# A change to a kernel

A Trainium2 kernel in Tile for eight cores. Each change is traced through the code before it is run; then its result is given, and at the end why.

## The inputs

From the reference program:

~~~python
kernel_name = 'mk_conv_preact_d2_conv_nhwc32_4b165c'
def setup_float32(seed: int = 0):
    np.random.seed(seed)
    _w = jnp.asarray
    def _rec_inputs():
        import jax
        import jax.numpy as jnp
        _gk = jax.random.key(0)
        x = -0.0002928 + 1 * jax.random.normal(jax.random.fold_in(_gk, 1), (16, 256, 32, 32), jnp.float32)
        return x
    x = _rec_inputs()
    def _L0_conv_setup():
        import jax, jax.numpy as jnp
        import numpy as np
        B, C, W, H = (16, 256, 32, 32)
        HEADS = 4
        key = jax.random.key(0)
        ks = jax.random.split(key, 9)
        d = C // HEADS
        return {'x': jax.random.normal(ks[0], (B, C, W, H), jnp.float32), 'Wq': jax.random.normal(ks[1], (C, C), jnp.float32) * 0.05, 'bq': jax.random.normal(ks[2], (C,), jnp.float32) * 0.05, 'Wk': jax.random.normal(ks[3], (C, C), jnp.float32) * 0.05, 'bk': jax.random.normal(ks[4], (C,), jnp.float32) * 0.05, 'Wv': jax.random.normal(ks[5], (C, C), jnp.float32) * 0.05, 'bv': jax.random.normal(ks[6], (C,), jnp.float32) * 0.05, 'rel_h': jax.random.normal(ks[7], (1, HEADS, d, 1, H), jnp.float32), 'rel_w': jax.random.normal(ks[8], (1, HEADS, d, W, 1), jnp.float32)}
    _L0_conv_all = _L0_conv_setup()
    _L0_conv_in = {k: v for k, v in _L0_conv_all.items() if k in ('Wq', 'bq', 'Wk', 'bk', 'Wv', 'bv', 'rel_h', 'rel_w', )}
    del _L0_conv_all
    def _L1_conv_setup():
        import jax, jax.numpy as jnp
        import numpy as np
        B, C, W, H = (16, 256, 32, 32)
        HEADS = 4
        key = jax.random.key(0)
        ks = jax.random.split(key, 9)
        d = C // HEADS
        return {'x': jax.random.normal(ks[0], (B, C, W, H), jnp.float32), 'Wq': jax.random.normal(ks[1], (C, C), jnp.float32) * 0.05, 'bq': jax.random.normal(ks[2], (C,), jnp.float32) * 0.05, 'Wk': jax.random.normal(ks[3], (C, C), jnp.float32) * 0.05, 'bk': jax.random.normal(ks[4], (C,), jnp.float32) * 0.05, 'Wv': jax.random.normal(ks[5], (C, C), jnp.float32) * 0.05, 'bv': jax.random.normal(ks[6], (C,), jnp.float32) * 0.05, 'rel_h': jax.random.normal(ks[7], (1, HEADS, d, 1, H), jnp.float32), 'rel_w': jax.random.normal(ks[8], (1, HEADS, d, W, 1), jnp.float32)}
    _L1_conv_all = _L1_conv_setup()
    _L1_conv_in = {k: v for k, v in _L1_conv_all.items() if k in ('Wq', 'bq', 'Wk', 'bk', 'Wv', 'bv', 'rel_h', 'rel_w', )}
    del _L1_conv_all
    return {
        "x": x,
        "L0_conv_Wq": _L0_conv_in["Wq"],
        "L0_conv_bq": _L0_conv_in["bq"],
        "L0_conv_Wk": _L0_conv_in["Wk"],
        "L0_conv_bk": _L0_conv_in["bk"],
        "L0_conv_Wv": _L0_conv_in["Wv"],
        "L0_conv_bv": _L0_conv_in["bv"],
        "L0_conv_rel_h": _L0_conv_in["rel_h"],
        "L0_conv_rel_w": _L0_conv_in["rel_w"],
        "L1_conv_Wq": _L1_conv_in["Wq"],
        "L1_conv_bq": _L1_conv_in["bq"],
        "L1_conv_Wk": _L1_conv_in["Wk"],
        "L1_conv_bk": _L1_conv_in["bk"],
        "L1_conv_Wv": _L1_conv_in["Wv"],
        "L1_conv_bv": _L1_conv_in["bv"],
        "L1_conv_rel_h": _L1_conv_in["rel_h"],
        "L1_conv_rel_w": _L1_conv_in["rel_w"],
    }
def setup_inputs():
    return {k: jnp.asarray(v).astype(jnp.bfloat16) for k, v in setup_float32(0).items()}
~~~

## The kernel

This version passes the check below.

~~~python
import concourse.bass as bass
import concourse.tile as tile
from concourse import mybir
from concourse.libnrt import PhysicalAddress, get_dma_mask_from_physical, logical_to_physical_core_id
BF = mybir.dt.bfloat16
F32 = mybir.dt.float32
I32 = mybir.dt.int32
ALU = mybir.AluOpType
AF = mybir.ActivationFunctionType
AX = mybir.AxisListType
ET = mybir.EngineType
NB = 2
HEADS, D = 4, 64
N = 1024
CT = 2
GROUPS = 16
PARTS = ((0, 512), (512, 256), (768, 256))
N_ARMS = 256
EPS = 1e-5
RECIP_LO, RECIP_HI = 1e-34, 1e25
WV_NORM = 100.0
CHECKS = 16 * 8 + 4
LNAMES = ("L0_conv_", "L1_conv_")
def input_shard_spec():
    return {"x": (("core_a", "core_b", "hbm"), None, None, None)}
class Net:
    def __init__(self, tc, ins, outs, fast, tag):
        self.tc, self.nc, self.ins, self.outs = tc, tc.nc, ins, outs
        self.fast, self.tag = fast, tag
        self.xh, self.vt, self.x1, self.zt, self.pt, self.ot, self.av = {}, {}, {}, {}, {}, {}, {}
        self.outt, self.ab, self.sq, self.gtmp = {}, {}, {}, {}
    def pools(self, stack):
        tc, t = self.tc, self.tag
        e = stack.enter_context
        self.const = e(tc.tile_pool(name=t + "const", bufs=1))
        self.work = e(tc.tile_pool(name=t + "work", bufs=2))
        PS = bass.MemoryType.PSUM
        self.ps_s = e(tc.tile_pool(name=t + "pss", bufs=2, space=PS))
        self.ps_av = e(tc.tile_pool(name=t + "psav", bufs=2, space=PS))
        self.ps_m = e(tc.tile_pool(name=t + "psm", bufs=2, space=PS))
    def load(self):
        nc, ins, cp = self.nc, self.ins, self.const
        self.x = [cp.tile([128, CT, N], BF, name=f"x{b}") for b in range(NB)]
        xin = ins["x"].rearrange("b (k p) w h -> b p k (w h)", p=128)
        nc.sync.dma_start(out=self.x[0][:, 0, :], in_=xin[0, :, 0, :])
        nc.scalar.dma_start(out=self.x[0][:, 1, 0:512], in_=xin[0, :, 1, 0:512])
        nc.sync.dma_start(out=self.x[0][:, 1, 512:N], in_=xin[0, :, 1, 512:N])
        nc.scalar.preload_act_table_set("natural_log_exp_and_others")
        self.wn = {(l, w): cp.tile([128, CT, 256], BF, name=f"wn{l}{w}") for l in range(2) for w in "qkv"}
        self.bqk16 = cp.tile([128, 2, HEADS], BF, name="bqk16")
        self.bv16 = cp.tile([128, 2, CT], BF, name="bv16")
        self.b0 = cp.tile([96, 2, D], BF, name="b0")
        self.rh = cp.tile([64, 2, HEADS, 32], BF, name="rh")
        self.rw = cp.tile([64, 2, HEADS, 32], BF, name="rw")
        def weight(l, w, q):
            q.dma_start(out=self.wn[l, w][:], in_=ins[LNAMES[l] + "W" + w].rearrange("(k p) c -> p k c", p=128))
        def rels(l, q):
            q.dma_start(out=self.rh[:, l], in_=ins[LNAMES[l] + "rel_h"].rearrange("a e d b h -> d (a e) (b h)"))
            q.dma_start(out=self.rw[:, l], in_=ins[LNAMES[l] + "rel_w"].rearrange("a e d w b -> d (a e) (w b)"))
        def biases(l, q):
            L = LNAMES[l]
            with nc.allow_non_contiguous_dma(reason="bias columns"):
                q.dma_start(out=self.bqk16[0:64, l], in_=ins[L + "bq"].rearrange("(e d) -> d e", d=D))
                q.dma_start(out=self.bqk16[64:128, l], in_=ins[L + "bk"].rearrange("(e d) -> d e", d=D))
                q.dma_start(out=self.bv16[:, l], in_=ins[L + "bv"].rearrange("(k p) -> p k", p=128))
        weight(0, "q", nc.sync)
        weight(0, "k", nc.sync)
        weight(0, "v", nc.sync)
        rels(0, nc.sync)
        for i, w in enumerate("qk"):
            nc.sync.dma_start(out=self.b0[64:96, i], in_=ins[LNAMES[0] + "b" + w][0:D].unsqueeze(0).to_broadcast([32, D]))
        nc.sync.dma_start(out=self.x[1][:], in_=xin[1])
        for l in range(2):
            biases(l, nc.sync)
        rels(1, nc.sync)
        for w in "qkv":
            weight(1, w, nc.sync)
        self.busy = cp.tile([128, 512], BF, name="busy")
        self.ident = cp.tile([128, 128], BF, name="ident")
        self.ones = cp.tile([128, 128], F32, name="ones")
        self.ones16 = cp.tile([128, 128], BF, name="ones16")
        self.eps = cp.tile([128, 1], F32, name="eps")
        self.zero = cp.tile([128, GROUPS], F32, name="zero")
        self.half = cp.tile([128, GROUPS], F32, name="half")
        nc.gpsimd.memset(self.half[:], -0.5)
        nc.vector.memset(self.busy[:], 0.0)
        nc.vector.memset(self.ident[:], 0.0)
        nc.gpsimd.affine_select(out=self.ident[:], in_=self.ident[:], compare_op=ALU.not_equal, fill=1.0,
                                base=0, pattern=[[-1, 128]], channel_multiplier=1)
        nc.vector.memset(self.ones16[:], 1.0)
        nc.vector.memset(self.ones[:], 1.0)
        nc.vector.memset(self.eps[:], EPS)
        nc.vector.memset(self.zero[:], 0.0)
        self.bqk = [cp.tile([128, HEADS], F32, name=f"bqk{l}") for l in range(2)]
        self.bv = [cp.tile([128, CT], F32, name=f"bv{l}") for l in range(2)]
        self.R = cp.tile([128, CHECKS], F32, name="recips")
        self.wz = [cp.tile([128, CT, HEADS, 128], BF, name=f"wz{l}") for l in range(2)]
        self.wv = [cp.tile([128, CT, 256], BF, name=f"wv{l}") for l in range(2)]
        self.y = [[cp.tile([128, 32, 32], BF, name=f"y{l}{h}") for h in range(HEADS)] for l in range(2)]
        self.st = {}
    def bias_casts(self, l):
        nc = self.nc
        nc.gpsimd.tensor_copy(self.bqk[l][:], self.bqk16[:, l])
        nc.gpsimd.tensor_copy(self.bv[l][:], self.bv16[:, l])
    def first_head(self):
        nc, cp, wk, x = self.nc, self.const, self.work, self.x[0]
        self.onehot = cp.tile([96, 32], BF, name="onehot")
        oneg = cp.tile([128, GROUPS], F32, name="oneg")
        gmean = cp.tile([128, 4, GROUPS, 2], F32, name="gmean")
        eye32 = cp.tile([32, 32], F32, name="eye32")
        with nc.allow_low_precision("one-hot"):
            nc.vector.tensor_reduce(self.onehot[:], self.ident[0:96].rearrange("p (a h) -> p h a", a=4), axis=AX.X,
                                    op=ALU.add)
        nc.vector.tensor_reduce(oneg[:], self.ident[:].rearrange("p (a g t) -> p g a t", a=4, t=2), axis=AX.XY,
                                op=ALU.add)
        nc.vector.tensor_scalar(gmean[:], oneg[:].unsqueeze(1).unsqueeze(3).to_broadcast([128, 4, GROUPS, 2]),
                                1.0 / (2 * 32 * 256), None, op0=ALU.mult)
        nc.vector.tensor_copy(eye32[:], self.ident[0:32, 0:32])
        hot = cp.tile([64, 4, 32], BF, name="hot")
        nc.vector.tensor_copy(hot[:], self.onehot[0:64].unsqueeze(1).to_broadcast([64, 4, 32]))
        sums = self.ps_av.tile([128, 2, 32], F32, name="tsums", tag="av")
        s = wk.tile([128, 2], F32, name="tsum", tag="tsum")
        def add_up(i, src, k, cs=range(8)):
            for c in cs:
                nc.tensor.matmul(sums[:, i], src[:, c * 128:(c + 1) * 128], self.ones16[:, 0:32],
                                 start=i == 0 and k == 0 and c == 0, stop=k == CT - 1 and c == 7,
                                 skip_group_check=True)
        sq = [wk.tile([128, N], BF, name=f"sqb{k}", tag=f"sqb{k}", bufs=1) for k in range(CT)]
        for c in (slice(0, 512), slice(512, 768)):
            nc.scalar.activation(sq[0][:, c], x[:, 0, c], AF.Square)
        for k, c in ((0, slice(768, N)), (1, slice(0, 512)), (1, slice(512, N))):
            nc.vector.tensor_tensor(sq[k][:, c], x[:, k, c], x[:, k, c], op=ALU.mult)
        early = self.ps_av.tile([128, 512], F32, name="early", tag="av")
        def warm(ps, *widths):
            for n in widths:
                nc.tensor.matmul(ps[:, 0:n], self.busy[:, 0:128], self.busy[:, 0:n], start=True, stop=True)
        warm(early, 512, 512, 512, 512, 256)
        add_up(0, x[:, 0], 0)
        warm(early, 512)
        add_up(0, x[:, 1], 1, range(4))
        add_up(1, sq[0], 0, (6, 7, 0, 1, 2, 3))
        add_up(0, x[:, 1], 1, range(4, 8))
        add_up(1, sq[1], 1, range(4))
        add_up(1, sq[0], 0, (4, 5))
        add_up(1, sq[1], 1, range(4, 8))
        nc.vector.tensor_copy(s[:], sums[:, :, 0])
        self.wtrans(0, "q", "s", (0,))
        self.wtrans(0, "k", "v", (0,))
        cps = self.ps_av.tile([128, 2], F32, name="cps", tag="av")
        nc.tensor.matmul(cps[:], gmean[:].rearrange("p a g t -> p (a g t)"), s[:], start=True, stop=True)
        (vevac,) = self.wtrans(0, "v", "s", (0,), True)
        wsp = self.ps_av.tile([64, 128], F32, name="wsp", tag="av")
        for k in range(CT):
            nc.tensor.matmul(wsp[:], self.ones16[:, 0:64], self.wz[0][:, k, 0, :], start=k == 0, stop=k == CT - 1)
        ztile = [self.ps_s.tile([128, 512], F32, name=f"zps0{hf}", tag="s") for hf in range(2)]
        zps = [ztile[hf][:] for hf in range(2)]
        wvt = self.ps_m.tile([64, 128], F32, name="wvt", tag="m")
        wvp = wvt[:]
        for hf in range(2):
            c = slice(hf * 512, hf * 512 + 512)
            for k in range(CT):
                nc.tensor.matmul(zps[hf], self.wz[0][:, k, 0, :], x[:, k, c], start=k == 0, stop=False)
        co = wk.tile([128, 8], F32, name="co", tag="co")
        nc.scalar.activation(co[:, 1:2], cps[:, 0:1], AF.Square)
        nc.vector.scalar_tensor_tensor(co[:, 2:3], cps[:, 1:2], co[:, 1:2], self.zero[:, 0:1], op0=ALU.subtract,
                                       op1=ALU.max)
        vevac()
        nmean = wk.tile([128, 1], F32, name="nmean", tag="nmean")
        nc.vector.tensor_scalar(nmean[:], cps[:, 0:1], -1.0, None, op0=ALU.mult)
        wsb = wk.tile([64, 128], F32, name="wsb", tag="wsb")
        fold = wk.tile([96, 128], BF, name="fold", tag="fold")
        nc.vector.tensor_scalar(wsb[:], wsp[:], nmean[0:64], None, op0=ALU.mult)
        nc.vector.tensor_copy(fold[0:64], wsb[:])
        for k in range(CT):
            nc.tensor.matmul(wvp, self.ones16[:, 0:64], self.wv[0][:, k, 0:128], start=k == 0, stop=k == CT - 1)
        vps = [self.ps_av.tile([128, 4, 128], F32, name=f"vps0{q}", tag="av") for q in range(2)]
        def raw_v(*js):
            for j in js:
                for k in range(CT):
                    nc.tensor.matmul(vps[j // 4][:, j % 4], x[:, k, j * 128:(j + 1) * 128], self.wv[0][:, k, 0:128],
                                     start=j % 4 == 0 and k == 0, stop=False, skip_group_check=True)
        raw_v(0)
        nc.vector.tensor_tensor(fold[32:64], wsb[32:64], fold[32:64], op=ALU.subtract)
        nc.scalar.activation(co[:, 3:4], co[:, 2:3], AF.Ln, bias=self.eps[:])
        nc.scalar.activation(co[:, 5:6], co[:, 3:4], AF.Exp, scale=-0.5)
        nc.scalar.activation(co[:, 4:5], co[:, 3:4], AF.Exp, scale=0.5)
        diag = wk.tile([32, 2, 32], F32, name="diag", tag="diag")
        nc.scalar.activation(diag[:, 0], eye32[:], AF.Copy, scale=co[0:32, 5:6])
        nc.scalar.activation(fold[64:96], self.b0[64:96].rearrange("p a d -> p (a d)"), AF.Copy, scale=co[64:96, 4:5])
        foldv = wk.tile([64, 128], BF, name="foldv", tag="foldv")
        nc.scalar.activation(foldv[:], wvp, AF.Copy, scale=nmean[0:64])
        nc.vector.tensor_tensor(co[:, 6:7], nmean[:], co[:, 5:6], op=ALU.mult)
        ab = [cp.tile([128, 32], F32, name=f"ab0{i}") for i in range(2)]
        rps = [self.ps_m.tile([128, 32], F32, name=f"rps{i}", tag="m")[:] for i in range(2)]
        nc.tensor.matmul(rps[0], self.ones[0:32], diag[:, 0], start=True, stop=True)
        nc.scalar.copy(ab[0][:], rps[0])
        nc.scalar.activation(diag[:, 1], eye32[:], AF.Copy, scale=co[0:32, 6:7])
        self.zt[0] = wk.tile([128, N], BF, name="z", tag="z", bufs=3)
        z = self.zt[0]
        yf = self.y[0][0][64:128].rearrange("p w h -> p (w h)")
        v3 = "p (w h) -> p w h"
        for hf in range(2):
            nc.tensor.matmul(zps[hf], fold[:], self.onehot[:].unsqueeze(1).to_broadcast([96, 16, 32]), start=False,
                             stop=True)
        nc.vector.scalar_tensor_tensor(foldv[32:64], wvp[32:64], nmean[32:64], foldv[32:64], op0=ALU.mult,
                                       op1=ALU.subtract)
        raw_v(1, 2)
        nc.tensor.matmul(rps[1], self.ones[0:32], diag[:, 1], start=True, stop=True)
        raw_v(3, 4, 5)
        def fold_v(q):
            nc.tensor.matmul(vps[q][:], hot[:].rearrange("p a h -> p (a h)"), foldv[:].unsqueeze(1).to_broadcast([64, 4, 128]), start=False, stop=True,
                             skip_group_check=True)
        for hf in range(2):
            c = slice(hf * 512, hf * 512 + 512)
            nc.vector.tensor_tensor(z[:, c].rearrange(v3, h=32), zps[hf].rearrange(v3, h=32),
                                    ab[0][:].unsqueeze(1).to_broadcast([128, 16, 32]), op=ALU.mult)
            if hf == 0:
                nc.scalar.copy(ab[1][:], rps[1])
            (nc.scalar.copy if hf == 0 else nc.vector.tensor_copy)(yf[:, c], z[0:64, c])
        self.more_v = [lambda: raw_v(6, 7), lambda: fold_v(0), lambda: fold_v(1)]
        self.first_v = [lambda q=q: nc.vector.tensor_scalar(
            self.vt[0][:, 4 * q:4 * q + 4, 0:2, 0:D], vps[q][:].rearrange("p j (e d) -> p j e d", d=D), co[:, 5:6], None,
            op0=ALU.mult) for q in range(2)]
        self.ab[0] = [ab[i][:].unsqueeze(1) for i in range(2)]
    def rel(self, l, h):
        shp = [64, 32, 32]
        self.nc.gpsimd.tensor_tensor(
            self.y[l][h][0:64], self.rh[:, l, h, :].unsqueeze(1).to_broadcast(shp),
            self.rw[:, l, h, :].unsqueeze(2).to_broadcast(shp), op=ALU.add)
    def wtrans(self, l, w, eng, kos=(0, 1), later=False):
        nc = self.nc
        evacs = []
        cp = nc.vector.tensor_copy if eng == "v" else nc.scalar.copy
        for ko in kos:
            ps = self.ps_m.tile([128, CT, 128], BF, name="wps", tag="m")
            for kc in range(CT):
                nc.tensor.transpose(ps[:, kc, :], self.wn[l, w][:, ko, kc * 128:(kc + 1) * 128], self.ident[:])
            if w == "v":
                dst, src = self.wv[l][:, :, ko * 128:(ko + 1) * 128], ps[:]
            else:
                o = 0 if w == "q" else 64
                dst, src = self.wz[l][:, :, 2 * ko:2 * ko + 2, o:o + 64], ps[:].rearrange("c k (e d) -> c k e d", d=D)
            evacs.append(lambda dst=dst, src=src: cp(dst, src))
            if not later:
                evacs.pop()()
        return evacs
    def gn_src(self, b, l):
        return self.x[b] if l == 0 else self.x1[b]
    def gn_square(self, b, l, k):
        x = self.gn_src(b, l)[:, k, :]
        sq = self.sq[b, k] = self.work.tile([128, N], F32, name="sq", tag="sq")
        self.nc.gpsimd.tensor_tensor(sq[:], x, x, op=ALU.mult)
    def gn_sums(self, b, l, k):
        nc, wk = self.nc, self.work
        x = self.gn_src(b, l)[:, k, :]
        if k == 0:
            self.st[b] = wk.tile([128, CT, 2, GROUPS], F32, name="st", tag="st")
        nc.vector.tensor_reduce(self.st[b][:, k, 0], x.rearrange("p (w g t) -> p g w t", g=GROUPS, t=2), axis=AX.XY,
                                op=ALU.add)
    def gn_squares(self, b, k):
        self.nc.vector.tensor_reduce(self.st[b][:, k, 1],
                                     self.sq[b, k][:].rearrange("p (w g t) -> p g w t", g=GROUPS, t=2), axis=AX.XY,
                                     op=ALU.add)
    def gn_both(self, b):
        pool, st = self.nc.gpsimd, self.st[b]
        both = self.work.tile([128, 2, GROUPS], F32, name="gboth", tag="gboth")
        self.both = [self.work.tile([128, 2, GROUPS], BF, name=f"gpair{i}", tag=f"gpair{i}") for i in range(2)]
        pool.tensor_tensor(both[:], st[:, 0], st[:, 1], op=ALU.add)
        pool.tensor_copy(self.both[0][:], both[:])
        pool.tensor_tensor(self.both[1][:], both[:], self.both[0][:], op=ALU.subtract)
    def gn_coef(self, b):
        nc, wk, st = self.nc, self.work, self.st[b]
        both = self.both
        ps = self.ps_m.tile([128, 2, GROUPS], F32, name="gnps", tag="m")
        for i in range(2):
            nc.tensor.matmul(ps[:], self.ones16[:], both[i][:], start=i == 0, stop=i == 1)
        m = wk.tile([128, 2, GROUPS], F32, name="gm", tag="gm")
        v = wk.tile([128, GROUPS], F32, name="gv", tag="gv")
        ab = wk.tile([128, 2, GROUPS], F32, name="gab", tag="gab")
        nc.vector.tensor_scalar(m[:], ps[:], 1.0 / (2 * 32 * 256), None, op0=ALU.mult)
        nc.vector.tensor_tensor(v[:], m[:, 0], m[:, 0], op=ALU.mult)
        nc.vector.tensor_tensor(v[:], m[:, 1], v[:], op=ALU.subtract)
        nc.vector.tensor_scalar(v[:], v[:], 0.0, EPS, op0=ALU.max, op1=ALU.add)
        self.gn = m, v, ab
    def gn_coef2(self, b):
        nc = self.nc
        m, v, ab = self.gn
        nc.gpsimd.tensor_tensor(ab[:, 0], v[:], self.half[:], op=ALU.pow)
        nc.gpsimd.tensor_tensor(ab[:, 1], m[:, 0], ab[:, 0], op=ALU.mult)
        nc.gpsimd.tensor_tensor(ab[:, 1], self.zero[:], ab[:, 1], op=ALU.subtract)
        self.ab[b] = [ab[:, i].unsqueeze(1).unsqueeze(3) for i in range(2)]
    def gn_apply(self, b, l, hf, parts=((0, 0), (0, 1), (1, 0), (1, 1)), sub=slice(0, 512)):
        nc, wk = self.nc, self.work
        x = self.gn_src(b, l)
        if hf == 0 and parts[0] == (0, 0) and sub.start == 0:
            self.xh[b] = wk.tile([128, CT, N], BF, name="xh", tag="xh", bufs=2)
        xh = self.xh[b]
        a, o = self.ab[b]
        if len(a.shape) == 4:
            view, shp = (lambda t: t.rearrange("p (w g t) -> p w g t", g=GROUPS, t=2)), [128, (sub.stop - sub.start) // 32, GROUPS, 2]
        else:
            view, shp = (lambda t: t.rearrange("p (w h) -> p w h", h=32)), [128, (sub.stop - sub.start) // 32, 32]
        c = slice(hf * 512 + sub.start, hf * 512 + sub.stop)
        for k, add in parts:
            e1 = nc.gpsimd if k else nc.vector
            if add:
                e1.tensor_tensor(view(xh[:, k, c]), view(self.gtmp[k][:, sub]), o.to_broadcast(shp), op=ALU.add)
            else:
                self.gtmp[k] = wk.tile([128, 512], F32, name="gtmp", tag=f"gtmp{k}", bufs=2)
                e1.tensor_tensor(view(self.gtmp[k][:, sub]), view(x[:, k, c]), a.to_broadcast(shp), op=ALU.mult)
    def projz(self, t, width=512):
        nc = self.nc
        b, l, h = self.unit(t)
        tiles = {}
        def step(half, c, k):
            if c == 0 and k == 0:
                if half == 0:
                    self.zt[t] = self.work.tile([128, N], BF, name="z", tag="z", bufs=3)
                tiles[half] = self.ps_m.tile([128, 512], F32, name="zps", tag="m")
            z, ps = self.zt[t], tiles[half]
            nc.tensor.matmul(ps[:, c:c + width], self.wz[l][:, k, h, :],
                             self.xh[b][:, k, half * 512 + c:half * 512 + c + width], start=k == 0, stop=k == CT - 1)
            if c + width == 512 and k == CT - 1:
                cols = slice(half * 512, half * 512 + 512)
                nc.vector.tensor_scalar(z[:, cols], ps[:], self.bqk[l][:, h:h + 1], None, op0=ALU.add)
                yf = self.y[l][h][64:128].rearrange("p w h -> p (w h)")
                nc.vector.tensor_copy(yf[:, cols], z[0:64, cols])
        return [lambda a=(half, c, k): step(*a) for half in range(2) for c in range(0, 512, width) for k in range(CT)]
    def value_tile(self, b):
        v = self.vt[b] = self.work.tile([128, 8, HEADS, D + 1], BF, name="vt", tag="vt", bufs=2)
        self.nc.gpsimd.memset(v[:, :, :, D:D + 1], 1.0)
    def projv(self, b, l):
        nc = self.nc
        tiles = {}
        def step(j):
            jp, i = j // 2, j % 2
            if j == 0:
                self.value_tile(b)
            if i == 0:
                tiles[jp] = self.ps_m.tile([128, 2, HEADS, D], F32, name="vps", tag="m")
            ps = tiles[jp]
            for k in range(CT):
                nc.tensor.matmul(ps[:, i].rearrange("p e d -> p (e d)"), self.xh[b][:, k, j * 128:(j + 1) * 128],
                                 self.wv[l][:, k, :], start=k == 0, stop=k == CT - 1)
            if i == 1:
                nc.vector.tensor_copy(self.vt[b][:, 2 * jp:2 * jp + 2, :, 0:D], ps[:])
        return [lambda j=j: step(j) for j in range(8)]
    def projv_pair(self, b, l, e0):
        nc = self.nc
        tiles = {}
        def step(j):
            q, i = j // 4, j % 4
            if i == 0:
                tiles[q] = self.ps_m.tile([128, 4, 2, D], F32, name="vps", tag="m")
            ps = tiles[q]
            for k in range(CT):
                nc.tensor.matmul(ps[:, i].rearrange("p e d -> p (e d)"), self.xh[b][:, k, j * 128:(j + 1) * 128],
                                 self.wv[l][:, k, e0 * D:e0 * D + 128], start=k == 0, stop=k == CT - 1)
            if i == 3:
                nc.vector.tensor_copy(self.vt[b][:, 4 * q:4 * q + 4, e0:e0 + 2, 0:D], ps[:])
        return [lambda j=j: step(j) for j in range(8)]
    def unit(self, t):
        b, l = ((0, 0), (1, 0), (0, 1), (1, 1))[t // 4]
        return b, l, t % 4
    def score(self, t, j):
        nc = self.nc
        b, l, h = self.unit(t)
        if j == 0:
            self.pt[t] = self.work.tile([128, 8, N], BF, name="pt", tag="pt", bufs=3)
        ps = self.ps_s.tile([128, N], F32, name="sps", tag="s")
        yf = self.y[l][h][:].rearrange("p w h -> p (w h)")
        for i in range(2):
            c = slice(i * 512, i * 512 + 512)
            nc.tensor.matmul(ps[:, c], self.zt[t][:, j * 128:(j + 1) * 128], yf[:, c], start=True, stop=True)
        nc.scalar.activation(self.pt[t][:, j], ps[:], AF.Exp)
    def score_last(self, t, s):
        nc = self.nc
        b, l, h = self.unit(t)
        if s == 0:
            self.pt[t] = self.work.tile([128, 8, N], BF, name="pt", tag="pt", bufs=3)
        part = (0, 0, 0, 0, 1, 1, 2, 2)[s]
        c0, w = PARTS[part]
        blocks = N // w
        j0 = (s - (0, 4, 6)[part]) * blocks
        ps = self.ps_s.tile([128, blocks, w], F32, name="sps", tag="s")
        q = self.y[l][h][:].rearrange("p w h -> p (w h)")[:, c0:c0 + w]
        for i in range(blocks):
            nc.tensor.matmul(ps[:, i], self.zt[t][:, (j0 + i) * 128:(j0 + i + 1) * 128], q, start=True, stop=True)
        step = blocks // 2 if s == 7 else blocks
        for i in range(0, blocks, step):
            nc.scalar.activation(self.pt[t][:, j0 + i:j0 + i + step, c0:c0 + w], ps[:, i:i + step], AF.Exp)
    def score_safe(self, t, m):
        nc, wk = self.nc, self.work
        b, l, h = self.unit(t)
        if m == 0:
            self.pt[t] = wk.tile([128, 8, N], BF, name="pt", tag="pt", bufs=3)
        ps = self.ps_s.tile([128, N], F32, name="sps", tag="s")
        yf = self.y[l][h][:].rearrange("p w h -> p (w h)")
        for i in range(2):
            nc.tensor.matmul(ps[:, i * 512:(i + 1) * 512], yf[:, m * 128:(m + 1) * 128],
                             self.zt[t][:, i * 512:(i + 1) * 512], start=True, stop=True)
        mx = wk.tile([128, 1], F32, name="mx", tag="mx")
        nc.vector.tensor_reduce(mx[:], ps[:], axis=AX.X, op=ALU.max)
        nc.vector.tensor_scalar(mx[:], mx[:], -1.0, None, op0=ALU.mult)
        pr = wk.tile([128, N], BF, name="pr", tag="pr")
        nc.scalar.activation(pr[:], ps[:], AF.Exp, bias=mx[:])
        for q in range(2):
            tp = self.ps_m.tile([128, 4, 128], BF, name="ptp", tag="m")
            for i in range(4):
                j = 4 * q + i
                nc.tensor.transpose(tp[:, i, :], pr[:, j * 128:(j + 1) * 128], self.ident[:])
            nc.vector.tensor_copy(self.pt[t][:, 4 * q:4 * q + 4, m * 128:(m + 1) * 128], tp[:])
    def attnv(self, t, m, js=range(8)):
        nc = self.nc
        b, l, h = self.unit(t)
        if m % 4 == 0 and js[0] == 0:
            self.av[t] = self.ps_av.tile([128, 4, D + 1], F32, name="av", tag="av")
        av = self.av[t]
        for j in js:
            nc.tensor.matmul(av[:, m % 4, :], self.pt[t][:, j, m * 128:(m + 1) * 128], self.vt[b][:, j, h, :],
                             start=j == 0 and (t > 0 or m in (0, 4)), stop=j == 7, skip_group_check=t == 0)
        if m % 4 == 3 and js[-1] == 7:
            self.normalize(t, m - 3, 4, av)
    def attnv_last(self, t, part, js):
        nc = self.nc
        b, l, h = self.unit(t)
        c0, w = PARTS[part]
        m0, n = c0 // 128, w // 128
        if js[0] == 0:
            self.av[t, part] = self.ps_av.tile([128, n, D + 1], F32, name="av", tag="av")
        av = self.av[t, part]
        for j in js:
            for i in range(n):
                m = m0 + i
                nc.tensor.matmul(av[:, i, :], self.pt[t][:, j, m * 128:(m + 1) * 128], self.vt[b][:, j, h, :],
                                 start=j == 0 and i == 0, stop=j == 7, skip_group_check=True)
        if js[-1] == 7:
            self.normalize(t, m0, n, av)
    def normalize(self, t, m0, n, av):
        nc = self.nc
        if t % 2 == 0 and m0 == 0:
            self.ot[t // 2] = self.work.tile([128, 8, 128], BF, name="o", tag="o", bufs=3)
        o = self.ot[t // 2]
        r = self.R[:, t * 8 + m0:t * 8 + m0 + n]
        nc.vector.reciprocal(r, av[:, :, D])
        c0 = (t % 2) * D
        nc.vector.tensor_tensor(o[:, m0:m0 + n, c0:c0 + D], av[:, :, 0:D], r.unsqueeze(2).to_broadcast([128, n, D]),
                                op=ALU.mult)
    def finish(self, t, half, rows=slice(0, 128), cols=None, split=False):
        cols = cols or slice(half * 512, half * 512 + 512)
        width = cols.stop - cols.start
        nc = self.nc
        b, l, h = self.unit(t)
        k = h // 2
        tiles = []
        def step(q):
            if q == 0:
                tiles.append(self.ps_m.tile([128, width], BF, name="fps", tag="m"))
            ps = tiles[0]
            for i in range(q * width // 256, (q + 1) * width // 256):
                nc.tensor.transpose(ps[0:rows.stop, i * 128:(i + 1) * 128],
                                    self.ot[t // 2][:, cols.start // 128 + i, 0:rows.stop], self.ident[:])
            if q == 1 and not split:
                evac()
        def evac():
            ps = tiles[0]
            if l == 0:
                if k == 0 and half == 0:
                    self.x1[b] = self.work.tile([128, CT, N], F32, name="x1", tag="x1", bufs=2)
                base, o = self.x[b], self.x1[b][:, k, cols]
            else:
                if half == 0 and rows.start == 0:
                    self.outt[b, k] = self.work.tile([128, N], BF, name="outt", tag="outt", bufs=4)
                base, o = self.x1[b], self.outt[b, k][rows, cols]
            nc.vector.scalar_tensor_tensor(o, ps[rows], self.bv[l][rows, k:k + 1], base[rows, k, cols], op0=ALU.add,
                                           op1=ALU.add)
        return [lambda q=q: step(q) for q in range(2)] + ([evac] if split else [])
    def value_norms(self):
        nc = self.nc
        for l in range(2):
            r = self.R[:, 128 + 2 * l:130 + 2 * l]
            nc.vector.tensor_reduce(r, self.wn[l, "v"][:], axis=AX.X, op=ALU.add, apply_absolute_value=True)
            nc.vector.tensor_scalar(r, r, RECIP_HI / WV_NORM, 1.0, op0=ALU.mult, op1=ALU.add)
    def count_good(self, i, lo, hi):
        nc, wk = self.nc, self.work
        eng = nc.gpsimd if i else nc.vector
        if i == 0:
            self.good = wk.tile([128, 1], BF, name="good", tag="good")
        g = wk.tile([128, hi - lo], BF, name="inwin", tag=f"inwin{i}")
        eng.tensor_scalar(g[:], self.R[:, lo:hi], RECIP_LO, None, op0=ALU.is_ge)
        if i:
            h = wk.tile([128, hi - lo], BF, name="below", tag="below")
            eng.tensor_scalar(h[:], self.R[:, lo:hi], RECIP_HI, None, op0=ALU.is_le)
            self.good2 = [g, h]
        else:
            eng.scalar_tensor_tensor(g[:], self.R[:, lo:hi], RECIP_HI, g[:], op0=ALU.is_le, op1=ALU.mult)
            with nc.allow_low_precision("counts up to 120"):
                eng.tensor_reduce(self.good[:], g[:], axis=AX.X, op=ALU.add)
FULL = slice(0, 128)
def schedule(net, ship, flag, done):
    fill = {}
    def at(t, j, f):
        fill.setdefault((t, j), []).append(f)
    halves = [(t, m, js) for t in range(13) for m in range(8) for js in (range(4), range(4, 8))]
    halves = iter(halves[0:8:2] + halves[1:8:2] + halves[8:])
    for s in (6, 7):
        for _ in range(2):
            at(0, s, lambda a=next(halves): net.attnv(*a))
    fewer = {(1, 2), (1, 3), (1, 4), (1, 5), (2, 6), (2, 7), (5, 4), (5, 5), (9, 2), (9, 3), (9, 4), (9, 5)}
    more = {(1, 6), (2, 5), (7, 0), (7, 1), (10, 6), (10, 7), (11, 0), (11, 1)}
    for g in range(10, 114):
        s = divmod(g, 8)
        for _ in range(2 - (s in fewer) + (s in more)):
            at(*s, lambda a=next(halves): net.attnv(*a))
    for m, j in enumerate((2, 3, 3, 4, 4, 5, 5, 6)):
        at(14, j, lambda m=m: net.attnv(13, m))
    for m, j in enumerate((1, 1, 1, 1, 2, 2, 3, 3)):
        at(15, j, lambda m=m: net.attnv(14, m))
    at(15, 2, lambda: send_half(0))
    at(15, 5, lambda: send_half(1))
    at(15, 7, lambda: send_last(0))
    for part, j0, slot in ((0, 0, 4), (0, 4, 5), (1, 0, 7), (1, 4, 7), (2, 0, 8)):
        at(15, slot, lambda part=part, j0=j0: net.attnv_last(15, part, range(j0, j0 + 4)))
    for k in range(CT):
        at(0, 2 + 3 * k, lambda k=k: net.gn_square(1, 0, k))
        at(1, 3 * k, lambda k=k: net.gn_sums(1, 0, k))
        at(1, 2 + 3 * k, lambda k=k: net.gn_squares(1, k))
    at(1, 7, lambda: net.gn_both(1))
    at(2, 1, lambda: net.gn_coef(1))
    at(2, 1, lambda: net.gn_coef2(1))
    for h in range(HEADS):
        at(3, 2 * h, lambda h=h: net.rel(1, h))
    for h in range(2, HEADS):
        at(0, 2 * h, lambda h=h: net.rel(0, h))
    at(0, 2, lambda: net.gn_apply(0, 0, 1, ((0, 0), (0, 1))))
    for i, w in enumerate("qkv"):
        for ko in range(2):
            at(*((5, 6), (5, 7), (6, 0), (6, 2), (6, 6), (6, 7))[2 * i + ko], lambda w=w, ko=ko: net.wtrans(1, w, "v", (ko,)))
    for hf in range(2):
        at(2, 6 + hf, lambda hf=hf: net.gn_apply(1, 0, hf))
    def spread(t, slots, steps):
        for j, f in zip(slots, steps):
            at(t + j // 8, j % 8, f)
    for t in range(16):
        b, l, h = net.unit(t)
        if h == 0:
            if t == 0:
                spread(0, (0, 2, 2), [lambda i=i: net.more_v[i]() for i in range(3)])
                for j, w in ((7, "v"), (5, "q"), (6, "k")):
                    at(0, j, lambda w=w: net.wtrans(0, w, "v", (1,)))
                spread(0, (3, 4), [lambda q=q: net.first_v[q]() for q in range(2)])
                spread(t, (12, 12, 13, 13, 22, 22, 23, 23), net.projv_pair(b, l, 2))
            else:
                spread(t, (0, 0, 2, 2, 4, 4, 6, 6), net.projv(b, l))
        if t + 1 < 16:
            if t == 0:
                spread(t, (1, 1, 5, 5), net.projz(t + 1))
            elif h == 0:
                spread(t, (1, 3, 5, 5), net.projz(t + 1))
            elif h == 2:
                spread(t - 1, range(7, 15) if t == 14 else range(6, 14), net.projz(t + 1, 256))
            elif h == 3:
                spread(t, (3, 4, 5, 6) if t > 3 else (1, 4, 5, 6), net.projz(t + 1))
            else:
                spread(t, (0, 1, 4, 5) if t in (5, 9) else (0, 1, 2, 3), net.projz(t + 1))
        if t % 2 == 1 and t < 12:
            k = h // 2
            steps = net.finish(t, 0) + net.finish(t, 1)
            if l == 0 and h == 3:
                spread(t + 2, (2, 2, 3, 3), steps)
                done_at = 3
            else:
                done_at = 6 if t == 11 else 7
                spread(t + 2, (3, 4, 5, 6) if t == 11 else (2, 3, 7, 7), steps)
            if l == 1:
                at(t + 2, done_at, lambda b=b, k=k: ship(net, b, k, FULL, slice(0, N)))
            else:
                spread(t + 2, (done_at + 1, done_at + 1, done_at + (4 if h == 3 else 8)),
                       [lambda b=b, k=k: net.gn_square(b, 1, k), lambda b=b, k=k: net.gn_sums(b, 1, k),
                        lambda b=b, k=k: net.gn_squares(b, k)])
                if h == 3:
                    at(t + 3, 1, lambda b=b: net.gn_both(b))
                    at(t + 3, 3, lambda b=b: net.gn_coef(b))
                    at(t + 3, 3, lambda b=b: net.gn_coef2(b))
                    for hf in range(2):
                        at(t + 3 + hf, (7 if t == 7 else 6) if hf == 0 else 1, lambda b=b, hf=hf: net.gn_apply(b, 1, hf))
    def send_head(t, hf):
        rows = slice(64 * (t % 2), 64 * (t % 2) + 64)
        for f in net.finish(t, hf, rows):
            f()
        if hf == 1:
            ship(net, 1, 0, rows, slice(0, N))
    def send_half(hf):
        for f in net.finish(14, hf, slice(0, 64)):
            f()
        ship(net, 1, 1, slice(0, 64), slice(512 * hf, 512 * hf + 512))
    def last_part(part):
        c0, w = PARTS[part]
        return slice(64, 128), slice(c0, c0 + w)
    def send_last(part):
        for f in net.finish(15, 0, *last_part(part)):
            f()
        ship(net, 1, 1, *last_part(part))
    for t, slots in ((12, (1, 3)), (13, (7, 8))):
        for hf in range(2):
            at(14 + slots[hf] // 8, slots[hf] % 8, lambda t=t, hf=hf: send_head(t, hf))
    at(13, 0, net.value_norms)
    at(15, 4, lambda: net.count_good(0, 0, 120))
    net.load()
    with net.tc.manual_schedule(engines={ET.PE, ET.Activation, ET.DVE, ET.Pool, ET.SP}):
        net.value_tile(0)
        net.rel(0, 0)
        net.first_head()
        for c in (0, 256):
            net.gn_apply(0, 0, 0, ((0, 0), (0, 1)), slice(c, c + 256))
        net.gn_apply(0, 0, 0, ((1, 0), (1, 1)))
        net.bias_casts(0)
        net.gn_apply(0, 0, 1, ((1, 0), (1, 1)))
        net.bias_casts(1)
        net.rel(0, 1)
        for t in range(16):
            for j in range(9):
                if j < 8:
                    (net.score_last if t == 15 else net.score)(t, j)
                for f in fill.get((t, j), []):
                    f()
        *turn, evac = net.finish(15, 0, *last_part(1), split=True)
        net.attnv_last(15, 2, (4, 5))
        net.attnv_last(15, 2, (6, 7))
        for f in turn:
            f()
        net.count_good(1, 120, CHECKS)
        evac()
        ship(net, 1, 1, *last_part(1))
        for f in net.finish(15, 0, *last_part(2)):
            f()
        flag(net)
        ship(net, 1, 1, *last_part(2))
        done(net)
def schedule_safe(net, ship):
    net.load()
    for l in range(2):
        net.bias_casts(l)
        for w in "qkv":
            net.wtrans(l, w, "v")
        for h in range(HEADS):
            net.rel(l, h)
    for t in range(16):
        b, l, h = net.unit(t)
        if h == 0:
            for k in range(CT):
                net.gn_square(b, l, k)
                net.gn_sums(b, l, k)
                net.gn_squares(b, k)
            net.gn_both(b)
            net.gn_coef(b)
            net.gn_coef2(b)
            for hf in range(2):
                net.gn_apply(b, l, hf)
            for f in net.projv(b, l):
                f()
        for f in net.projz(t):
            f()
        for m in range(8):
            net.score_safe(t, m)
        for m in range(8):
            net.attnv(t, m)
        if t % 2 == 1:
            for f in net.finish(t, 0) + net.finish(t, 1):
                f()
            if l == 1:
                ship(net, b, h // 2)
SHIPS = 9
def kernel_body(tc, ins, outs):
    from contextlib import ExitStack
    nc = tc.nc
    out = outs[0]
    dram = nc.dram_tensor("recv", [2, 8, 128, N], BF)
    groups = [list(range(8))]
    outv = out.rearrange("(r b) (k p) w h -> r b k p (w h)", b=NB, p=128)
    def arms(engines):
        for arm in tc.SwitchCoreId(engines, n=N_ARMS):
            rank = arm.logical % 8
            node = arm.node_id_4 & 1
            dst = logical_to_physical_core_id(arm.logical - rank, node, trn_type="TRN2")
            yield arm, rank, dst
    def fast(passed):
        with ExitStack() as stack:
            keep = stack.enter_context(tc.tile_pool(name="keep", bufs=1))
            late = [keep.tile([128, 8, N // 4 if i > 1 else N], BF, name=f"late{i}") for i in range(4)]
            counts = keep.tile([1, CHECKS - 119], F32, name="counts")
            flag = keep.tile([1, 1], F32, name="flag")
            flags = keep.tile([1, 8, 1], F32, name="flags")
            cc = stack.enter_context(tc.collective(replica_groups=groups, sems=11,
                                                   shared_outs=[dram[:], late[0][:], late[1][:], late[2][:], late[3][:], flags[:]]))
            net = Net(tc, ins, outs, True, "f")
            net.pools(stack)
            count = [0]
            def ship(net, b, k, rows, cols):
                i = count[0]
                count[0] += 1
                sem = cc.sems[i]
                src = net.outt[b, k][rows, cols]
                def land(r):
                    return dram[i, r] if i < 2 else late[i - 5][rows, r] if i > 6 else late[k][rows, r, cols]
                if i < 7:
                    for part in ([slice(0, 512), slice(512, 768), slice(768, N)] if i == 0 else [cols]):
                        nc.sync.dma_start(out=outv[0, b, k, rows, part], in_=net.outt[b, k][rows, part])
                for arm, rank, dst in arms([ET.Pool]):
                    pa = PhysicalAddress.from_phys(dst)
                    if rank:
                        mask = get_dma_mask_from_physical(arm.pa.phys, dst)
                        cc.remote_dma(land(rank), src, remote_sem=sem, pid=pa.pnc, routing_id=arm.pa.rid,
                                      dma_engine_mask=mask, local_sem=cc.sems[10])
                    else:
                        got = [land(r) for r in range(1, 8)]
                        if i == 0:
                            cc.wait_entry_barrier(synchronizes=got)
                        cc.wait_inc(sem, 3 * 16 + 4 * 8, acquire=got)
                for arm, rank, dst in arms([ET.SP]):
                    if rank == 0:
                        if i < 2:
                            nc.sync.dma_start(out=outv[1:8, b, k], in_=dram[i, 1:8])
                        else:
                            nc.sync.dma_start(out=outv[1:8, b, k, rows, cols].rearrange("r p n -> p r n"),
                                              in_=late[i - 5][rows, 1:8] if i > 6 else late[k][rows, 1:8, cols])
            def send_flag(net):
                n = CHECKS - 120
                ps = net.ps_av.tile([1, 1 + n], F32, name="cnt", tag="av")
                nc.tensor.matmul(ps[:, 0:1], net.ones16[:, 0:1], net.good[:], start=True, stop=True)
                for i in range(2):
                    nc.tensor.matmul(ps[:, 1:1 + n], net.ones16[:, 0:1], net.good2[i][:], start=i == 0, stop=i == 1)
                nc.scalar.activation(counts[:], ps[:], AF.Copy, accum_out=flag[:])
                nc.scalar.dma_start(out=outv[0, 1, 1, 64:128, 512:N], in_=net.outt[1, 1][64:128, 512:N])
                cc.remote_dma_broadcast_einops(flags[:], flag[:], remote_sem=cc.sems[9], repeat="R p f -> S p R f",
                                                local_sem=cc.sems[10])
            def done(net):
                cc.wait_inc(cc.sems[9], 16, acquire=[flags[:]])
                with nc.allow_low_precision("counts"):
                    nc.vector.tensor_reduce(passed[:], flags[:], axis=AX.XY, op=ALU.add)
                flag_inc = nc.gpsimd.remote_dma_broadcast_local_sem_inc
                for arm, rank, dst in arms([ET.Pool]):
                    mine = SHIPS * get_dma_mask_from_physical(arm.pa.phys, dst).bit_count() if rank else 0
                    cc.wait_inc(cc.sems[10], mine + flag_inc, block_collective=True,
                                acquire_for_writing=[flag[:]] + [net.outt[b, k][:] for b in range(NB) for k in range(CT)])
            schedule(net, ship, send_flag, done)
    def safe():
        with ExitStack() as stack:
            keep = stack.enter_context(tc.tile_pool(name="skeep", bufs=1))
            every = [keep.tile([128, 8, N], BF, name=f"every{i}") for i in range(2)]
            net = Net(tc, ins, outs, False, "g")
            net.pools(stack)
            count = [0]
            def ship(net, b, k):
                buf = every[count[0] % 2]
                count[0] += 1
                with tc.collective(replica_groups=groups, shared_outs=[buf[:]], sems=1) as cc:
                    cc.remote_dma_broadcast_einops(buf[:], net.outt[b, k][:], remote_sem=cc.sems[0],
                                                   repeat="R p f -> S p R f")
                    cc.wait_inc(cc.sems[0], 16, acquire=[buf[:]])
                nc.sync.dma_start(out=outv[:, b, k].rearrange("r p n -> p r n"), in_=buf[:])
            schedule_safe(net, ship)
    with tc.tile_pool(name="verdict", bufs=1) as vp:
        passed = vp.tile([1, 1], I32, name="passed")
        fast(passed)
        count = nc.values_load(passed[0:1, 0:1])
        with tc.If(count != 8 * 128 * (120 + 2 * (CHECKS - 120)), preferred_fallthrough_block=False):
            safe()
def kernel(tc, ins, outs):
    kernel_body(tc, ins, outs)
~~~

## The check

Each version is built for the chip and then run in the instruction-level simulator with its race detector on. The run must end, and the outputs must be finite and agree with the reference within bounds. A version can fail by a data race, a semaphore race, a deadlock, NaN or inf, wrong values, a read of memory that it has not written, or a refusal by the build. The simulator fills memory that was never written with NaN and refuses most reads of bytes that still belong to an earlier tile. Tile gives a tile its slot at its first write; tiles of one tag take their slots in the order in which the code first writes them, while other ready work may be reordered; a deadlock over slots is found when the kernel is built.

## Change 1, to the kernel above

~~~diff
--- before.py
+++ after.py
@@ -503,10 +503,9 @@
         fill.setdefault((t, j), []).append(f)
     halves = [(t, m, js) for t in range(13) for m in range(8) for js in (range(4), range(4, 8))]
     halves = iter(halves[0:8:2] + halves[1:8:2] + halves[8:])
-    for s in (6, 7):
-        for _ in range(2):
-            at(0, s, lambda a=next(halves): net.attnv(*a))
-    fewer = {(1, 2), (1, 3), (1, 4), (1, 5), (2, 6), (2, 7), (5, 4), (5, 5), (9, 2), (9, 3), (9, 4), (9, 5)}
+    for s in (6, 7, 8, 9):
+        at(s // 8, s % 8, lambda a=next(halves): net.attnv(*a))
+    fewer = {(1, 2), (1, 3), (1, 4), (1, 5), (2, 0), (2, 1), (5, 4), (5, 5), (9, 2), (9, 3), (9, 4), (9, 5)}
     more = {(1, 6), (2, 5), (7, 0), (7, 1), (10, 6), (10, 7), (11, 0), (11, 1)}
     for g in range(10, 114):
         s = divmod(g, 8)
@@ -526,16 +525,16 @@
         at(1, 3 * k, lambda k=k: net.gn_sums(1, 0, k))
         at(1, 2 + 3 * k, lambda k=k: net.gn_squares(1, k))
     at(1, 7, lambda: net.gn_both(1))
-    at(2, 1, lambda: net.gn_coef(1))
-    at(2, 1, lambda: net.gn_coef2(1))
+    at(2, 2, lambda: net.gn_coef(1))
+    at(2, 2, lambda: net.gn_coef2(1))
     for h in range(HEADS):
         at(3, 2 * h, lambda h=h: net.rel(1, h))
     for h in range(2, HEADS):
         at(0, 2 * h, lambda h=h: net.rel(0, h))
-    at(0, 2, lambda: net.gn_apply(0, 0, 1, ((0, 0), (0, 1))))
+    at(0, 1, lambda: net.gn_apply(0, 0, 1, ((0, 0), (0, 1))))
     for i, w in enumerate("qkv"):
         for ko in range(2):
-            at(*((5, 6), (5, 7), (6, 0), (6, 2), (6, 6), (6, 7))[2 * i + ko], lambda w=w, ko=ko: net.wtrans(1, w, "v", (ko,)))
+            at(*((2, 4), (2, 7), (3, 0), (3, 3), (6, 6), (6, 7))[2 * i + ko], lambda w=w, ko=ko: net.wtrans(1, w, "v", (ko,)))
     for hf in range(2):
         at(2, 6 + hf, lambda hf=hf: net.gn_apply(1, 0, hf))
     def spread(t, slots, steps):
@@ -545,16 +544,16 @@
         b, l, h = net.unit(t)
         if h == 0:
             if t == 0:
-                spread(0, (0, 2, 2), [lambda i=i: net.more_v[i]() for i in range(3)])
-                for j, w in ((7, "v"), (5, "q"), (6, "k")):
-                    at(0, j, lambda w=w: net.wtrans(0, w, "v", (1,)))
-                spread(0, (3, 4), [lambda q=q: net.first_v[q]() for q in range(2)])
-                spread(t, (12, 12, 13, 13, 22, 22, 23, 23), net.projv_pair(b, l, 2))
+                spread(0, (0, 1, 2), [lambda i=i: net.more_v[i]() for i in range(3)])
+                for j, w in ((10, "v"), (7, "q"), (7, "k")):
+                    at(j // 8, j % 8, lambda w=w: net.wtrans(0, w, "v", (1,)))
+                spread(0, (3, 5), [lambda q=q: net.first_v[q]() for q in range(2)])
+                spread(t, (12, 12, 13, 13, 16, 16, 17, 17), net.projv_pair(b, l, 2))
             else:
                 spread(t, (0, 0, 2, 2, 4, 4, 6, 6), net.projv(b, l))
         if t + 1 < 16:
             if t == 0:
-                spread(t, (1, 1, 5, 5), net.projz(t + 1))
+                spread(t, (3, 4, 5, 6), net.projz(t + 1))
             elif h == 0:
                 spread(t, (1, 3, 5, 5), net.projz(t + 1))
             elif h == 2:
~~~

### Trace

1. The hunks, in order.
- First `attnv` halves: four halves of head 0 go one each to (0,6), (0,7), (1,0), (1,1), where they were two each at (0,6), (0,7). `fewer` swaps (2,6), (2,7) for (2,0), (2,1). Touches tag "av" and reads of `pt`, `vt`.
- `gn_coef(1)` and `gn_coef2(1)` go from (2,1) to (2,2): a `gnps` tile of tag "m".
- `gn_apply(0,0,1)` for k=0 goes from (0,2) to (0,1): `gtmp[0]`, `xh[0]`.
- Layer 1 `wtrans` for q, k goes from (5,6), (5,7), (6,0), (6,2) to (2,4), (2,7), (3,0), (3,3): `wps` tiles of tag "m", `wz[1]`.
- `more_v` goes to (0,0), (0,1), (0,2). Layer 0 `wtrans` ko=1 goes to v (1,2), q (0,7), k (0,7). `first_v` goes to (0,3), (0,5). The second half of `projv_pair` goes to (2,0), (2,1).
- `projz(1)` goes to (0,3) to (0,6): tag "m".

2. Count of halves. The list holds 13*8*2 = 208. Four are taken first; `range(10, 114)` gives 104 slots, so 208 - 12 + 8 = 204. The total is 208, so `next(halves)` never runs dry. Each of the four new `at` calls evaluates its default argument in order, giving (m0,lo), (m1,lo), (m2,lo), (m3,lo). Then (1,2) to (1,5) hold one each: m0 to m3, hi.

3. Does the later spacing break the shared bank of `av[0]`? Start is `j == 0 and (t > 0 or m in (0, 4))`, so at t=0 only m0 lo clears the bits. m1 to m3 lo find clear bits and overwrite, and the hi halves accumulate. The Trainium skill's PSUM page states this idiom as valid for disjoint columns. Slots 65 columns wide are disjoint, and 4*65*4 = 1040 bytes fit one 2 KiB bank. Closed.

4. Is `vt[0]` ready? `first_v[0]` at (0,3) writes blocks 0 to 3 of heads 0 and 1, before m0 lo at (0,6). `first_v[1]` at (0,5) writes blocks 4 to 7, before the hi halves at (1,2). `raw_v(6,7)` at (0,0), `fold_v(0)` at (0,1) and `fold_v(1)` at (0,2) come before both evacuations. The "av" slots of `vps00` and `vps01` are freed by those two evacuations, before `av[0]` at (0,6) and its second tile at (1,6). Closed.

5. `attnv` pace in turn 2: (1,6) has m4 lo, m4 hi, m5 lo; (1,7) has m5 hi, m6 lo; (2,0) m6 hi; (2,1) m7 lo; (2,2) m7 hi and head 1 m0 lo. Head 0 ends at (2,2), before `pt[3]` needs its slot at (3,0). Head 1 m3 hi is at (2,5), so `ot[0]` rows 0 to 3 are ready for `finish(1, 0)` at (3,2). Closed.

6. `projz(1)` needs `xh[0]` and `wz[0]` of head 1. The ko=0 transposes of `first_head` wrote heads 0 and 1. `gn_apply` of half 1, k=0 now runs at (0,1), and half 1 is multiplied at (0,5). `projz(2)` at (1,0) needs head 2, written by q and k at (0,7). `projv_pair` from (1,4) needs `wv[0]` columns 128 to 255, written at (1,2). All writers come before the readers.

7. Tag "m" has `bufs=2` (`self.ps_m = e(tc.tile_pool(name=t + "psm", bufs=2, space=PS))`). Which tiles are open at each changed slot, with PE held to code order by `manual_schedule`?
- (0,3) to (0,6): `projz(1)`, one tile at a time. (0,7): two `wps`, each evacuated at once.
- (1,2): `wps` evacuated at once, then half 1 of `projz(2)`. (1,4), (1,5): one `vps`.
- (1,6) to (2,1): half 0 of `projz(3)`, from `spread(t - 1, ... range(6, 14), net.projz(t + 1, 256))` with t=2. (2,0), (2,1) add `vps` q=1. Two are open, and both are evacuated in (2,1).
- (2,2): `gnps`, read by `gn_coef`, then half 1 of `projz(3)`, open until (2,5). (2,4) adds one `wps`: two.
- (2,7) and (3,0): one `wps`, nothing else open.

8. Slot (3,3). What is open there? `projz(4)` comes from t=3, h=3: `spread(t, (3, 4, 5, 6) if t > 3 else (1, 4, 5, 6), net.projz(t + 1))`. t=3 is not above 3, so half 0 allocates and runs k=0 at (3,1), and runs k=1 with its evacuation at (3,4). That tile is open across (3,2) and (3,3).
`finish(1, 0)` comes from t=1 (l=0, h=1, so the else branch, `done_at` 7): `spread(t + 2, ... (2, 3, 7, 7), steps)`. Its `step(0)` makes `fps` and writes two transposes at (3,2). Its `step(1)` writes two more at (3,3), and only then `evac()` reads the tile. That is the second open tile.

9. In which order does (3,3) run? `fill` keeps insertion order. The `wtrans(1, "k", "v", (1,))` entry comes from the `for i, w in enumerate("qkv")` loop, which precedes `for t in range(16)`, where the `finish` steps are inserted. So (3,3) runs score, two `attnv` halves, then `wtrans`, then `finish` `step(1)`. At `nc.tensor.transpose(ps[:, kc, :], ...)` a third "m" tile gets its first write while both slots are held.

10. Can either slot be released first? `fps` is released after its `evac`, which needs the transposes of `step(1)`; these sit behind the `wps` transposes on PE. The `zps` tile is released after the `tensor_scalar` and needs the k=1 matmul at (3,4), also behind them on PE. The release waits for PE to pass an instruction that itself waits for the release. DVE cannot help, since both evacuations read results not yet produced.

11. Could reordering save it? The kernel names PE and DVE in `manual_schedule(engines={ET.PE, ET.Activation, ET.DVE, ET.Pool, ET.SP})`, which ties these engines to the written order. Is the count of open tiles read too strictly? The old sites check it: (5,7) and (6,0) hold half 0 of `projz(7)` plus one `wps`, two in all; at (6,2) `wtrans` runs before half 1 of `projz(7)` allocates; at (5,6) `wtrans` runs before half 0 does. None needs a third tile. The cycle at (3,3) is new.

12. Remaining place: `gn_coef2` at (2,2) still precedes `gn_apply(1, 0, 0)` at (2,6), and `wz[1]` is first read by the projections for turn 8, well after its new writes. Both close.

13. Weighing: every other move keeps writers before readers and at most two "m" tiles open. The one fault is three live tiles on a tag of two slots at (3,3), certain under the kept PE order and visible when the kernel is built. The forecast is a deadlock over PSUM slots between `wps`, `fps` and `zps`.

Verdict before the run: it deadlocks (chance of passing: 4 in 100).

### Result

The version deadlocked.

~~~text
concourse.bass_interp.DeadlockException: Deadlock detected!
Tile wps_771 (needed by I-772, InstMatmult from kernel.py::237) is waiting for a slot of tag 'm' of pool 'fpsm' (bufs=2); all of that tag's slots are held by fps_756, zps_740.
If the tiles on a line above must be live at the same time, raise bufs= for their tag or give some of them another tag.
Core 0, ins I-773, InstMatmult from kernel.py::237 deadlocked waiting for instruction I-772, InstMatmult from kernel.py::237 to start in instruction I-773
Core 0, ins I-774, InstTensorCopy from kernel.py::243 deadlocked waiting for instruction I-772, InstMatmult from kernel.py::237 to complete in instruction I-774
Core 0, ins I-774, InstTensorCopy from kernel.py::243 deadlocked waiting for instruction I-773, InstMatmult from kernel.py::237 to complete in instruction I-774
Core 0, ins I-775, InstMatmult from kernel.py::461 deadlocked waiting for instruction I-773, InstMatmult from kernel.py::237 to start in instruction I-775
Core 0, ins I-776, InstMatmult from kernel.py::461 deadlocked waiting for instruction I-775, InstMatmult from kernel.py::461 to start in instruction I-776
Core 0, ins I-778, InstTensorScalarPtr from kernel.py::475 deadlocked waiting for instruction I-776, InstMatmult from kernel.py::461 to complete in instruction I-778
Core 0, ins I-778, InstTensorScalarPtr from kernel.py::475 deadlocked waiting for instruction I-775, InstMatmult from kernel.py::461 to complete in instruction I-778
Core 0, ins I-778, InstTensorScalarPtr from kernel.py::475 deadlocked waiting for instruction I-774, InstTensorCopy from kernel.py::243 to start in instruction I-778
Core 0, ins I-780, InstMatmult from kernel.py::374 deadlocked waiting for instruction I-776, InstMatmult from kernel.py::461 to start in instruction I-780
Core 0, ins I-781, InstMatmult from kernel.py::374 deadlocked waiting for instruction I-780, InstMatmult from 
~~~

## Trying a fix

Steps 8 to 10 found this fault: `wps_771` is the layer 1 `k` transpose at (3, 3), `zps_740` is half 0 of `projz(4)`, and `fps_756` is `finish(1, 0)`. The repair needs a slot where two of these are not open; (3, 1) precedes both first writes.

~~~diff
--- before.py
+++ after.py
@@ -535,5 +535,5 @@
     for i, w in enumerate("qkv"):
         for ko in range(2):
-            at(*((2, 4), (2, 7), (3, 0), (3, 3), (6, 6), (6, 7))[2 * i + ko], lambda w=w, ko=ko: net.wtrans(1, w, "v", (ko,)))
+            at(*((2, 4), (2, 7), (3, 0), (3, 1), (6, 6), (6, 7))[2 * i + ko], lambda w=w, ko=ko: net.wtrans(1, w, "v", (ko,)))
     for hf in range(2):
         at(2, 6 + hf, lambda hf=hf: net.gn_apply(1, 0, hf))
~~~

At (3, 1) the `wtrans` entry was inserted before `projz(4)`, so `wps` is written and its evacuation issued before `zps` opens, and `fps` opens only at (3, 2). At most two "m" tiles are then open. At (3, 3) only `zps` and `fps` remain. The data needs only `wn[1, "k"]` and `ident`, and `wz[1]` is read much later. The other moved slots count to two at most. A fault hidden behind the first is the remaining, small risk. Chance of passing: 91 in 100.

The patched version passed the check.

The run confirms that with the second `k` transpose at (3, 1) the version builds and passes; it was not run on a chip. The patch cures the fault for the check: the third open "m" tile at (3, 3) is gone. It gives up only that transpose's placement at (3, 3). By the code, (3, 7) would also serve, since `projz(4)` and `finish(1, 0)` are then evacuated; no run tested it.

## Why change 1 failed

The rule is that a third tile of a two-slot tag cannot get its first write when the releases of both held slots stand behind it in PE's written order. It comes from `bufs=2`, the kept order of `manual_schedule` and the printed waits. Before the change, each of the four layer 1 q and k sites, (5,6) to (6,2), met at most one other open "m" tile.

On a chip. The build stops while the instructions are being ordered, so no program exists and nothing reaches a chip.

The trace in hindsight. The forecast of a deadlock was right, and steps 8 to 10 decided it. Step 11's reading of `manual_schedule` is borne out for PE by the printed start-to-start waits. Recounted: 4 + 104*2 - 12 + 8 = 208 halves, 1040 bytes per `av` tile, and at most two open "m" tiles at the other changed slots. The patched version keeps the other moves, among them `wtrans` at (2,4), `gn_coef` at (2,2), `first_v` at (0,5) and `projz(1)` at (0,3) to (0,6), so its pass supports steps 2 to 7 and 12 for the moves taken together; no run tested one of them alone.

To carry over. When a change moves a producer of a two-slot PSUM tag to another slot of a hand-ordered schedule, list at that slot each tile of the tag already written but not yet evacuated, and use the order in which the `at` calls insert entries within the slot.
